# A change to a kernel

A Trainium2 kernel in raw Bass. Each change is traced through the code before it is run; then its result is given, and at the end why.

## The inputs

From the reference program:

~~~python
kernel_name = 'mk_conv_preact_d4_conv_nhwc768_r4_266d65'
~~~

The reference program's inputs, by name, type and shape:

~~~text
x: float32 [8, 32, 32, 192]
L0_conv_rope: float32 [1024, 32]
L0_conv_qkv_w: float32 [192, 576]
L0_conv_qkv_b: float32 [576]
L0_conv_proj_w: float32 [192, 192]
L0_conv_proj_b: float32 [192]
L1_conv_in_proj_w: float32 [192, 192]
L1_conv_conv_w: float32 [96, 1, 3, 3]
L1_conv_conv_b: float32 [96]
L1_conv_x_proj_w: float32 [4, 44, 96]
L1_conv_dt_projs_w: float32 [4, 96, 12]
L1_conv_dt_projs_b: float32 [4, 96]
L1_conv_A_logs: float32 [384, 16]
L1_conv_Ds: float32 [384]
L1_conv_out_norm_g: float32 [96]
L1_conv_out_norm_b: float32 [96]
L1_conv_out_proj_w: float32 [192, 96]
L2_conv_qkv_w: float32 [576, 192]
L2_conv_qkv_b: float32 [576]
L2_conv_proj_w: float32 [192, 192]
L2_conv_proj_b: float32 [192]
L2_conv_rel_pos_h: float32 [27, 16]
L2_conv_rel_pos_w: float32 [27, 16]
L3_conv_w_qkv: float32 [192, 576]
L3_conv_w_out: float32 [192, 192]
~~~

## The kernel

This version passes the check below. Parts that the changes do not touch are left out, as marked.

~~~python
from contextlib import ExitStack
import numpy as np
import concourse.bass as bass
from concourse import mybir
F32 = mybir.dt.float32
F32R = mybir.dt.float32r
BF16 = mybir.dt.bfloat16
ALU = mybir.AluOpType
ACT = mybir.ActivationFunctionType
AX = mybir.AxisListType
B, H, W, C = 8, 32, 32, 192
N = H * W
NH, HD = 12, 16
CP = 96
NC = C // CP
P = 128
NT = N // P
HF = 512
NHF = N // HF
NBUF = 4
# ... lines 21 to 31 stand in the diff
KD, NS, R = 4, 16, 12
# ... lines 33 to 35 left out
BANDS = CP // 32
# ... lines 37 to 47 stand in the diff
FR = P // W
def constants():
# ... lines 50 to 54 left out
    rot = np.zeros((CP, CP), np.float32)
# ... lines 56 to 68 left out
    far = np.where(seen, 0.0, BIG).astype(np.float32)
# ... lines 70 to 80 left out
    lo = np.zeros((QR, 1), np.float32)
# ... lines 82 to 106 stand in the diff
        self.mx_used = sem(f"{L}_mx_used")
        self.mt = sem(f"{L}_mt")
        self.nm = sem(f"{L}_nm")
        self.nm_in = sem(f"{L}_nm_in")
        self.st_ps = sem(f"{L}_st_ps")
        self.pt = sem(f"{L}_pt")
        self.pt_used = sem(f"{L}_pt_used")
# ... lines 114 to 119 stand in the diff
        self.oc = [sem(f"{L}_oc{i}") for i in range(NC)]
        self.proj_ps = sem(f"{L}_proj_ps")
        self.x_done = sem(f"{L}_x_done")
        if L == "C":
            self.rq_ps = sem(f"{L}_rq_ps")
# ... lines 125 to 134 stand in the diff
        self.z_used = sem(f"{L}_z_used")
        self.u_conv = sem(f"{L}_u_conv")
        self.u_gate = sem(f"{L}_u_gate")
        self.u = sem(f"{L}_u")
        self.dtp_ps = sem(f"{L}_dtp_ps")
        self.mag = sem(f"{L}_mag")
        self.relu = sem(f"{L}_relu")
        self.dtp_used = sem(f"{L}_dtp_used")
        self.ex = sem(f"{L}_ex")
        self.ex1 = sem(f"{L}_ex1")
        self.ln = sem(f"{L}_ln")
        self.soft = sem(f"{L}_soft")
        self.dt_hi = sem(f"{L}_dt_hi")
        self.du_hi = sem(f"{L}_du_hi")
        self.dt_lo = sem(f"{L}_dt_lo")
        self.du_lo = sem(f"{L}_du_lo")
        self.brep_ps = sem(f"{L}_brep_ps")
        self.brep = sem(f"{L}_brep")
        self.crep_ps = sem(f"{L}_crep_ps")
        self.crep = sem(f"{L}_crep")
        self.dt_ps = sem(f"{L}_dt_ps")
        self.da = sem(f"{L}_da")
        self.du_ps = sem(f"{L}_du_ps")
        self.bt = sem(f"{L}_bt")
        self.h = sem(f"{L}_h")
        self.hc = sem(f"{L}_hc")
        self.y = sem(f"{L}_y")
        self.ysb = sem(f"{L}_ysb")
        self.mean_ps = sem(f"{L}_mean_ps")
        self.sq = sem(f"{L}_sq")
        self.var_ps = sem(f"{L}_var_ps")
        self.rln = sem(f"{L}_rln")
        self.yz = sem(f"{L}_yz")
        self.out_ps = sem(f"{L}_out_ps")
def allocate(nc, ctx):
    m = Space()
    def sb(stack, name, shape, dt=F32):
        return stack.enter_context(nc.sbuf_tensor(name, shape, dt))
    def ps(name, shape):
        return ctx.enter_context(nc.psum_tensor(name, shape, F32))
    m.ring = ps("ring", [P, SLOTS, N])
    m.s1 = m.ring[:, 0, :].rearrange("p (a n) -> p a n", a=2)
    m.s2 = m.ring[:, 1:SLOTS, :]
    m.px = ps("px", [P, 2, HF])
    m.x = sb(ctx, "x", [CP, NC, N])
    m.xn = sb(ctx, "xn", [CP, NC, N])
# ... lines 181 to 188 left out
    m.ident = sb(ctx, "ident", [P, P])
# ... lines 190 to 197 stand in the diff
    for L in ATTN:
        m.w[L] = Space()
        m.w[L].qkv = sb(ctx, f"qkv_w{L}", [CP, NC, 3 * C])
# ... lines 201 to 207 stand in the diff
    m.inw = sb(ctx, "inw", [CP, NC, C])
# ... lines 209 to 223 left out
    with ExitStack() as stage:
# ... lines 225 to 228 left out
        m.near_rows = sb(stage, "near_rows", [DR - QR + MR, N], F32R)
# ... lines 230 to 232 left out
        m.rel_in = [sb(stage, f"rel_in{i}", [QR, H, H]) for i in range(2)]
# ... lines 234 to 261 stand in the diff
    with ExitStack() as scan:
# ... lines 263 to 272 left out
        m.hs = [sb(scan, f"hs{i}", [P, N]) for i in range(HSS)]
# ... lines 274 to 281 stand in the diff
    def sem(name):
        return ctx.enter_context(nc.semaphore(name))
# ... lines 284 to 287 left out
    m.rows_out = sem("rows_out")
# ... lines 289 to 303 stand in the diff
    nc.vector.drain()
    for c in range(NC):
        nc.vector.bn_aggr(m.mv[:, c, :], m.gn[:, c, :, :])
    nc.vector.drain()
# ... lines 308 to 332 stand in the diff
    return ps.rearrange("p a n -> p (a n)")
SLOTS = 3
STEPS = {"A": NT, "C": NT, "D": NT // 2}
UNITS = {L: NH * n for L, n in STEPS.items()}
# ... lines 337 to 342 stand in the diff
        queries = [(P * min(max(t - 1, 0), NT - 3), 3 * P) for t in range(NT)]
# ... lines 344 to 346 left out
def relatives(L, n):
# ... lines 348 to 351 left out
    h, left = divmod(n + 4, STEPS[L])
    return [(h, left)] if 0 < h < NH and left < 2 else []
# ... lines 354 to 361 stand in the diff
            units.append(("scores", n))
# ... lines 363 to 371 left out
def settle(eng, m):
    eng.sem_inc(m.settled, 1)
def attn_tensor(nc, pe, m, L, b):
    s, w = m.s[L], m.w[L]
# ... lines 376 to 413 stand in the diff
        i = place[unit]
        if i >= SLOTS:
            old = units[i - SLOTS]
            if old[0] == "scores":
                pe.wait_ge(s.mx_used, total * b + old[1] + 1)
            elif old[0] == "weights":
# ... lines 420 to 430 stand in the diff
            arrived(h)
        settle(pe, m)
        table = (m.relh, m.relw)[axis]
        qs = m.qs[h % NBUF]
# ... lines 435 to 438 left out
    def scores(n):
# ... lines 440 to 447 left out
        for a in range(2):
            if L == "D":
                t = 2 * i + a
                k0, nk = keys[t]
                last = nc.tensor.matmul(out[:, a * HF:a * HF + nk], m.qs[u][0:DR, t * P:(t + 1) * P],
# ... lines 453 to 459 stand in the diff
        last.then_inc(s.s_ps, 1)
    def maxima(h):
        out = claim(("maxima", h))
        pe.wait_ge(s.mx_used, total * b + steps * (h + 1))
        nc.tensor.transpose(out[0:NT, 0:P], m.mx[h % 2][:], m.ident[:]).then_inc(s.mt, 1)
    def weights(g):
        h, i = divmod(g, steps)
# ... lines 467 to 473 stand in the diff
                q0, nq = queries[t]
                last = nc.tensor.matmul(out[:, a * HF:a * HF + nq], m.ks[u][0:DR + MR, t * P:(t + 1) * P],
# ... lines 476 to 482 stand in the diff
    def seen_by(parity, f):
        return [t for t in range(parity, NT, 2) if queries[t][0] < (f + 1) * HF and sum(queries[t]) > f * HF]
# ... lines 485 to 490 stand in the diff
            t = 2 * i + parity
            q0, nq = queries[t]
            pt = m.pt[unit % PTB][:, parity * nq:(parity + 1) * nq] if L == "D" else m.pt[(unit - 1 + parity) % PTB]
            for f in range(NHF):
                lo, hi = max(q0, f * HF), min(q0 + nq, (f + 1) * HF)
                if lo < hi:
                    g, tiles = 2 * parity + f, seen_by(parity, f)
                    last = nc.tensor.matmul(m.px[32 * g:32 * g + 32, h % 2, lo - f * HF:hi - f * HF],
# ... lines 499 to 505 stand in the diff
            scores(n)
        if maxima_ready(L, n):
# ... lines 508 to 515 stand in the diff
            if L == "D" and g >= 1:
                values(*divmod(g - 1, steps))
    values(NH - 1, NT // 2 - 1)
    pe.wait_ge(s.pt, total * b + total)
    for kc in range(NC):
        pe.wait_ge(s.oc[kc], b + 1)
# ... lines 522 to 528 left out
def attn_scalar(nc, act, m, L, b):
    s, w = m.s[L], m.w[L]
    steps, total, lead = STEPS[L], UNITS[L], LEAD[L]
# ... lines 532 to 550 stand in the diff
                             by_image(m.ring[0:H, slot[("relative", h, axis)], :], axis), ACT.Copy).then_inc(s.rq_hi, 1)
    def weights(g):
        act.wait_ge(s.st_ps, total * b + g + 1)
        if g >= PTB:
            act.wait_ge(s.pt_used, total * b + g - PTB + 1)
        ps, pt = m.ring[:, slot[("weights", g)], :], m.pt[g % PTB][:]
        if L == "D":
            nq = queries[0][1]
            ps = ps.rearrange("p (a n) -> p a n", a=2)[:, :, 0:nq]
            pt = pt[:, 0:2 * nq].rearrange("p (a n) -> p a n", a=2)
        nc.scalar.activation(pt, ps, ACT.Exp, scale=1.0 if L == "C" else HD ** -0.5).then_inc(s.pt, 1)
    def outputs(h):
        act.wait_ge(s.pt_used, total * b + steps * (h + 1))
# ... lines 564 to 570 stand in the diff
# ... lines 571 to 575 left out
def attn_vector(nc, dve, m, L, b):
    s, w = m.s[L], m.w[L]
    steps, total, lead = STEPS[L], UNITS[L], LEAD[L]
# ... lines 579 to 622 stand in the diff
        hi = rq[axis * H:(axis + 1) * H, :].bitcast(F32).rearrange("p (r c) -> p r c", r=H)
        lo = rq[(axis + 2) * H:(axis + 3) * H, :].rearrange("p (r c) -> p r c", r=H)
        nc.vector.tensor_tensor(lo, by_image(m.ring[0:H, slot[("relative", h, axis)], :], axis), hi,
                                ALU.subtract).then_inc(s.rq, 1)
    def scores(n):
# ... lines 628 to 631 left out
        ps = m.ring[:, slot[("scores", n)], :]
        if L == "D":
            out = m.mx[h % 2][:, 2 * i:2 * i + 2]
            ps = ps.rearrange("p (a n) -> p a n", a=2)[:, :, 0:keys[0][1]]
        else:
            out = m.mx[h % 2][:, i:i + 1]
        nc.vector.tensor_reduce(out, ps, AX.X, ALU.max).then_inc(s.mx_used, 1)
# ... lines 639 to 673 stand in the diff
        if maxima_ready(L, n):
            negated(n // steps - 1)
# ... lines 676 to 678 left out
        if n == lead + 8 * steps:
            reciprocals(0)
# ... lines 681 to 686 stand in the diff
        psum = flat(m.s1[0:CP, :, :]) if c == 0 else m.s2[0:CP, 0, :]
        if L in BIASED:
            nc.vector.scalar_tensor_tensor(m.x[:, c, :], psum, w.pb[:, c:c + 1], m.x[:, c, :],
                                           ALU.add, ALU.add).then_inc(s.x_done, 1)
        else:
            nc.vector.tensor_tensor(m.x[:, c, :], psum, m.x[:, c, :], ALU.add).then_inc(s.x_done, 1)
# ... lines 693 to 755 stand in the diff
    def spread(c):
        sp.wait_ge(s.rd_out, 16 * (NC * b + c + 1))
        if c == 1:
            settle(sp, m)
            sp.wait_ge(s.rb_in, BACK_IN * (NC * b + 1))
# ... lines 761 to 796 stand in the diff
# ... lines 797 to 807 left out
# ... lines 808 to 814 stand in the diff
                last = nc.tensor.matmul(m.s2[0:CP, o, f * HF:(f + 1) * HF], m.inw[:, kc, o * CP:(o + 1) * CP],
                                        m.xn[:, kc, f * HF:(f + 1) * HF], start=kc == 0, stop=kc == NC - 1)
# ... lines 817 to 899 left out
        last = nc.tensor.matmul(m.s1[0:CP, f, :], m.mean[:], m.t0[:, f * HF:(f + 1) * HF], start=True, stop=True)
# ... lines 901 to 903 left out
        last = nc.tensor.matmul(m.s2[0:CP, 0, f * HF:(f + 1) * HF], m.mean[:], m.dt[:, f * HF:(f + 1) * HF],
                                start=True, stop=True)
# ... lines 906 to 933 left out
        turn = KD * b + k
# ... lines 935 to 939 left out
        turn = KD * b + k
# ... lines 941 to 994 left out
    s1 = flat(m.s1[0:CP, :, :])
# ... lines 996 to 1005 left out
        last = nc.vector.scalar_tensor_tensor(acc, m.pad[:, a // 3:a // 3 + H, a % 3:a % 3 + W],
                                              m.convw[:, a:a + 1], acc, ALU.mult, ALU.add)
# ... lines 1008 to 1086 left out
        psum = s1 if c == 0 else m.s2[0:CP, 1, :]
# ... lines 1088 to 1099 left out
def build(nc, d, out):
    ctx = ExitStack()
    nc.disable_value_cache = True
    with ctx:
# ... lines 1104 to 1106 left out
        def _(sp):
# ... lines 1108 to 1117 left out
# ... lines 1118 to 1127 stand in the diff
                sp.dma_start(dst, src).then_inc(m.const_in, 16)
# ... lines 1129 to 1137 stand in the diff
                sp.dma_start(m.cos[:], d["cos"]).then_inc(m.rope_in, 16)
                sp.dma_start(m.sin[:], d["sin"]).then_inc(m.rope_in, 16)
                for L in ATTN:
                    attn_sync(nc, sp, m, L, b)
                sp.wait_ge(m.s["D"].x_done, NC * b + NC)
                sp.dma_start(out[bass.ds(b, 1)].rearrange("a c p n -> p (a c) n"), m.x[:]) \
                    .then_inc(m.out_done, 16)
                sp.wait_ge(m.out_done, 16 * b + 16)
                settle(sp, m)
        @block.vector
# ... lines 1148 to 1155 stand in the diff
            nc.vector.tensor_copy(m.far_rows[:], m.far_in[:]).then_inc(m.rounded, 1)
            nc.vector.tensor_copy(m.near_rows[:], m.near_in[:]).then_inc(m.rounded, 1)
# ... lines 1158 to 1164 stand in the diff
            dve.wait_ge(m.a_exp, 1)
# ... lines 1166 to 1191 left out
        def _(pe):
            pe.wait_ge(m.const_in, 16 * CONSTANTS)
            for k in range(KD):
# ... lines 1195 to 1200 stand in the diff
                scan_tensor(nc, pe, m, b)
                attn_tensor(nc, pe, m, "C", b)
                attn_tensor(nc, pe, m, "D", b)
# ... lines 1204 to 1213 left out
def layout(i):
# ... lines 1215 to 1217 left out
    d["sin"], d["cos"] = np.tile(rope[0], (CP // HD, 1)), np.tile(rope[1], (CP // HD, 1))
    d["qkv_wA"], d["proj_wA"] = chunks(i["L0_conv_qkv_w"]), chunks(i["L0_conv_proj_w"])
    d["qkv_wC"], d["proj_wC"] = chunks(i["L2_conv_qkv_w"].T), chunks(i["L2_conv_proj_w"].T)
# ... lines 1221 to 1227 stand in the diff
    for n in ("h", "w"):
# ... lines 1229 to 1256 left out
~~~

## The check

Each version is built for the chip and then run in the instruction-level simulator with its race detector on. The run must end, and the outputs must be finite and agree with the reference within bounds. A version can fail by a data race, a semaphore race, a deadlock, NaN or inf, wrong values, a read of memory that it has not written, or a refusal by the build. The simulator fills memory that was never written with NaN and refuses most reads of bytes that still belong to an earlier tile. The race detector takes semaphore waits and drains, with what follows from them, as order. Queue order serves between TensorE's matmuls and transposes, except in the row-tile case below; on another engine it does not order a compute instruction's write after an earlier compute instruction's read, whatever the distance. It also counts as data races, when nothing orders them, two engines on one PSUM bank and 32-partition quadrant, reads included; two matmuls from different row tiles of one tiling mode into one bank and quadrant; and two Pool instructions in which different Q7 cores both read or both write the same 16 partitions, the cores being counted from each operand's start partition. A wait on an engine's compute instruction covers its earlier compute instructions. Most reads of SBUF or PSUM bytes last written under another tensor's name are refused, padding included.

## Change 1, to the kernel above

~~~diff
--- before.py
+++ after.py
@@ -21,11 +21,9 @@
 HC = NH // NC
 QR = 3 * HD
 TWO = (2, 1)
-THREE = (3, 2, 1)
-BR = sum(THREE) * HD
 DR = QR + 2 * W
 VC = 32
-MR, MB = 2, 3
+MR = 2
 GROUP = 6
 A_LOG_MAX = 84.0
 CONSTANTS = 41
@@ -37,11 +35,10 @@
 HSS, HCS = 3, 6
 WIN = 7
 KROWS = 10
-STORED = {"A": (16 * 6, 16 * 6), "C": (16 * 10, 16 * 6), "D": (16 * 4, 16 * 4)}
-FIRST_STORED = {L: (q // 2, k // 2) for L, (q, k) in STORED.items()}
-HEAD_IN = {"A": 16 * 2 * len(THREE), "C": 16 * (2 * len(THREE) + len(TWO)), "D": 16 * 2 * len(TWO)}
-MAX_IN = {"A": 16 * MB, "C": 16 * MB, "D": 16 * MR}
-OUT_IN = 16 * 2 * NHF
+STORED = 16 * 4
+HEAD_IN = 16 * 2 * len(TWO)
+MAX_IN = 16 * MR
+OUT_IN = 16 * NHF
 BACK_IN = 16 * HC
 ROWS_IN = 16 * 2 * NBUF
 BIG = -2.0 ** 100
@@ -82,25 +79,29 @@
     lo[2 * HD:3 * HD] = -1.0
     c["lorows"] = lo
     return c
+LAYERS = ("A", "B", "C", "D")
 ATTN = ("A", "C", "D")
 BIASED = ("A", "C")
 class Space:
     pass
 class NormSignals:
+    def __init__(self, sem):
+        self.stats = sem("stats")
+        self.stat_sums = sem("stat_sums")
+        self.var = sem("var")
+        self.rstd = sem("rstd")
+        self.xn = sem("xn")
+class AttentionSignals:
     def __init__(self, sem, L):
-        self.stats = sem(f"{L}_stats")
-        self.stat_sums = sem(f"{L}_stat_sums")
-        self.var = sem(f"{L}_var")
-        self.rstd = sem(f"{L}_rstd")
-        self.xn = sem(f"{L}_xn")
-class AttentionSignals(NormSignals):
-    def __init__(self, sem, L):
-        NormSignals.__init__(self, sem, L)
         self.qk_ps = sem(f"{L}_qk_ps")
-        self.raw = sem(f"{L}_raw")
         if L == "A":
+            self.raw = sem(f"{L}_raw")
             self.rot_ps = sem(f"{L}_rot_ps")
-        self.split = sem(f"{L}_split")
+            self.rot_used = sem(f"{L}_rot_used")
+            self.cosine = sem(f"{L}_cosine")
+            self.rotated = sem(f"{L}_rotated")
+        self.hi = sem(f"{L}_hi")
+        self.lo = sem(f"{L}_lo")
         self.v_ps = sem(f"{L}_v_ps")
         self.v_used = sem(f"{L}_v_used")
         self.s_ps = sem(f"{L}_s_ps")
@@ -114,6 +115,9 @@
         self.odd = sem(f"{L}_odd")
         self.os = sem(f"{L}_os")
         self.o_in = sem(f"{L}_o_in")
+        self.dn_in = sem(f"{L}_dn_in")
+        if L != "D":
+            self.ones_in = sem(f"{L}_ones_in")
         self.rdn = sem(f"{L}_rdn")
         self.rd_out = sem(f"{L}_rd_out")
         self.rb_in = sem(f"{L}_rb_in")
@@ -125,10 +129,9 @@
             self.rq_hi = sem(f"{L}_rq_hi")
             self.rq = sem(f"{L}_rq")
         self.stored = [sem(f"{L}_stored{i}") for i in range(2)]
-        self.heads = [sem(f"{L}_heads{i}") for i in range(2)]
-class ScanSignals(NormSignals):
+        self.heads = [sem(f"{L}_heads{i}") for i in range(NBUF)]
+class ScanSignals:
     def __init__(self, sem, L):
-        NormSignals.__init__(self, sem, L)
         self.xz_ps = sem(f"{L}_xz_ps")
         self.xh = sem(f"{L}_xh")
         self.z_gate = sem(f"{L}_z_gate")
@@ -190,8 +193,6 @@
     m.group = sb(ctx, "group", [CP, CP])
     m.mean = sb(ctx, "mean", [CP, CP])
     m.rot = sb(ctx, "rot", [CP, CP])
-    m.qb = [sb(ctx, f"qb{i}", [BR + MB, N], BF16) for i in range(NBUF)]
-    m.kb = [sb(ctx, f"kb{i}", [BR + MB, N], BF16) for i in range(NBUF)]
     m.hot = sb(ctx, "hot", [P, N], F32R)
     m.vo = sb(ctx, "vo", [P, NT, NH, VC])
     m.w = {}
@@ -201,7 +202,7 @@
         m.w[L].proj = sb(ctx, f"proj_w{L}", [CP, NC, C])
         if L in BIASED:
             m.w[L].qkb = sb(ctx, f"qk_b{L}", [CP, 4])
-            m.w[L].vb = sb(ctx, f"v_b{L}", [P, 2, NH, HD])
+            m.w[L].vb = sb(ctx, f"v_b{L}", [CP, NC])
             m.w[L].pb = sb(ctx, f"proj_b{L}", [CP, NC])
     m.relh = sb(ctx, "relh", [QR, H, H], F32R)
     m.relw = sb(ctx, "relw", [QR, W, W], F32R)
@@ -234,28 +235,25 @@
     attn = ExitStack()
     m.qs = [sb(attn, f"qs{i}", [DR + MR, N], F32R) for i in range(NBUF)]
     m.ks = [sb(attn, f"ks{i}", [DR + MR, N], F32R) for i in range(NBUF)]
-    with ExitStack() as split:
-        m.cos = sb(split, "cos", [CP, N])
-        m.sin = sb(split, "sin", [CP, N])
-        m.raw = [sb(split, f"raw{i}", [CP, N]) for i in range(2)]
-        m.ra = sb(split, "ra", [CP, N])
-        m.rs = sb(split, "rs", [CP, N])
-        m.hi = [sb(split, f"hi{i}", [CP, N], F32R) for i in range(2)]
-        m.lo = [sb(split, f"lo{i}", [CP, N], F32R) for i in range(2)]
-        m.part = [sb(split, f"part{i}", [CP, 3, N], BF16) for i in range(2)]
-    with ExitStack() as heads:
-        m.pt = [sb(heads, f"pt{i}", [P, N]) for i in range(PTB)]
-        m.rq = [sb(heads, f"rq{i}", [P, N], F32R) for i in range(NBUF)]
-        m.odd = [sb(heads, f"odd{i}", [64, HF]) for i in range(2)]
-        m.os = [sb(heads, f"os{i}", [64, HF]) for i in range(2)]
-        m.ocm = sb(heads, "ocm", [CP, NC, N])
-        m.rb = sb(heads, "rb", [CP, NC, N])
-        m.dn = [sb(heads, f"dn{i}", [NT * HC, P]) for i in range(NC)]
-        m.rdn = [sb(heads, f"rdn{i}", [NT * HC, P]) for i in range(NC)]
-        m.mx = [sb(heads, f"mx{i}", [P, NT]) for i in range(2)]
-        m.nm = sb(heads, "nm", [NT, MR, P], F32R)
-        m.nb = sb(heads, "nb", [NT, MB, P], BF16)
-        m.nr = sb(heads, "nr", [NT, P])
+    m.pt = [sb(attn, f"pt{i}", [P, N]) for i in range(PTB)]
+    m.rq = [sb(attn, f"rq{i}", [P, N], F32R) for i in range(NBUF)]
+    m.odd = [sb(attn, f"odd{i}", [64, HF]) for i in range(2)]
+    m.os = [sb(attn, f"os{i}", [64, HF]) for i in range(2)]
+    m.dn = [sb(attn, f"dn{i}", [NT * HC, P]) for i in range(NC)]
+    m.rdn = [sb(attn, f"rdn{i}", [NT * HC, P]) for i in range(NC)]
+    m.mx = [sb(attn, f"mx{i}", [P, NT]) for i in range(2)]
+    m.nm = sb(attn, "nm", [NT, MR, P], F32R)
+    m.raw = [sb(attn, f"raw{i}", [CP, N]) for i in range(2)]
+    m.hi = [sb(attn, f"hi{i}", [CP, N], F32R) for i in range(2)]
+    m.lo = [sb(attn, f"lo{i}", [CP, N], F32R) for i in range(2)]
+    with ExitStack() as early:
+        m.cos = sb(early, "cos", [CP, N])
+        m.sin = sb(early, "sin", [CP, N])
+        m.ra = [sb(early, f"ra{i}", [CP, N]) for i in range(2)]
+        m.rs = sb(early, "rs", [CP, N])
+    with ExitStack() as late:
+        m.ocm = sb(late, "ocm", [CP, NC, N])
+        m.rb = sb(late, "rb", [CP, NC, N])
     attn.close()
     with ExitStack() as conv:
         m.pad = sb(conv, "pad", [CP, H + 2, W + 2])
@@ -274,8 +272,7 @@
         m.hc = [sb(scan, f"hc{i}", [P, N]) for i in range(HCS)]
     m.qd = nc.dram_tensor("q_split", (2, C, N), F32, kind="Internal").ap()
     m.kd = nc.dram_tensor("k_split", (2, C, N), F32, kind="Internal").ap()
-    m.qp = nc.dram_tensor("q_parts", (3, C, N), BF16, kind="Internal").ap()
-    m.kp = nc.dram_tensor("k_parts", (3, C, N), BF16, kind="Internal").ap()
+    m.one = nc.dram_tensor("one_rows", (MR, N), F32, kind="Internal").ap()
     m.far = nc.dram_tensor("far_rounded", (DR - QR, N), F32, kind="Internal").ap()
     m.near = nc.dram_tensor("near_rounded", (DR - QR + MR, N), F32, kind="Internal").ap()
     m.rd = nc.dram_tensor("reciprocals", (NC, NT * HC, P), F32, kind="Internal").ap()
@@ -289,15 +286,17 @@
     m.rows_in = sem("rows_in")
     m.a_exp = sem("a_exp")
     m.wdt_ps = sem("wdt_ps")
+    m.vb_ps = sem("vb_ps")
     m.x_in = sem("x_in")
     m.rope_in = sem("rope_in")
     m.settled = sem("settled")
     m.out_done = sem("out_done")
+    m.norm = NormSignals(sem)
     m.s = {L: AttentionSignals(sem, L) for L in ATTN}
     m.s["B"] = ScanSignals(sem, "B")
     return m
 def norm_vector(nc, dve, m, L, b):
-    s = m.s[L]
+    s, turn = m.norm, len(LAYERS) * b + LAYERS.index(L)
     for c in range(NC):
         for f in range(NHF):
             nc.vector.bn_stats(m.gn[:, c, f, :], m.x[:, c, f * HF:(f + 1) * HF])
@@ -308,25 +307,25 @@
     nc.vector.tensor_tensor(m.gt[:], m.mv[:, :, 0], m.mv[:, :, 0], ALU.mult)
     nc.vector.drain()
     nc.vector.tensor_tensor(m.mv[:, :, 1], m.mv[:, :, 1], m.gt[:], ALU.add).then_inc(s.stats, 1)
-    dve.wait_ge(s.stat_sums, b + 1)
+    dve.wait_ge(s.stat_sums, turn + 1)
     nc.vector.tensor_copy(m.gs[:], m.px[0:CP, 1, 0:2 * NC].rearrange("p (c s) -> p c s", c=NC))
     nc.vector.drain()
     nc.vector.tensor_tensor(m.gt[:], m.gs[:, :, 0], m.gs[:, :, 0], ALU.mult)
     nc.vector.drain()
     nc.vector.tensor_tensor(m.gv[:], m.gs[:, :, 1], m.gt[:], ALU.subtract).then_inc(s.var, 1)
-    dve.wait_ge(s.rstd, b + 1)
+    dve.wait_ge(s.rstd, turn + 1)
     for c in range(NC):
         nc.vector.tensor_scalar(m.xn[:, c, :], m.x[:, c, :], m.gs[:, c, 0:1], m.gr[:, c:c + 1],
                                 ALU.subtract, ALU.mult).then_inc(s.xn, 1)
 def norm_scalar(nc, act, m, L, b):
-    s = m.s[L]
-    act.wait_ge(s.var, b + 1)
+    s, turn = m.norm, len(LAYERS) * b + LAYERS.index(L)
+    act.wait_ge(s.var, turn + 1)
     nc.scalar.activation(m.gl[:], m.gv[:], ACT.Ln, bias=m.eps[:, 0:1])
     nc.scalar.drain()
     nc.scalar.activation(m.gr[:], m.gl[:], ACT.Exp, scale=-0.5).then_inc(s.rstd, 1)
 def norm_tensor(nc, pe, m, L, b):
-    s = m.s[L]
-    pe.wait_ge(s.stats, b + 1)
+    s, turn = m.norm, len(LAYERS) * b + LAYERS.index(L)
+    pe.wait_ge(s.stats, turn + 1)
     nc.tensor.matmul(m.px[0:CP, 1, 0:2 * NC], m.group[:], m.mv[:].rearrange("p c s -> p (c s)"),
                      start=True, stop=True).then_inc(s.stat_sums, 1)
 def flat(ps):
@@ -337,6 +336,11 @@
 LEAD = {"A": 13, "C": 13, "D": 8}
 PTB = 4
 JOBS = [(0, 0), (1, 0), (0, 1), (1, 1)]
+VTILES = 4
+LATE = {2: ("tokens", 0), 4: ("tokens", 1), 6: ("job", 2), 8: ("rotated", 2), 9: ("job", 3), 11: ("rotated", 3)}
+def late(L, n):
+    unit = LATE.get(n)
+    return [unit] if unit and (L == "A" or unit[0] != "rotated") else []
 def spans(L):
     if L == "D":
         keys = [(W * min(max(FR * t - WIN // 2, 0), H - KROWS), W * KROWS) for t in range(NT)]
@@ -354,8 +358,9 @@
 def maxima_ready(L, n):
     return n % STEPS[L] == 0 and 0 < n <= UNITS[L]
 def ring(L):
-    units = []
+    units = [("job", 0), ("job", 1)] + ([("rotated", 0), ("rotated", 1)] if L == "A" else [])
     for n in range(UNITS[L] + LEAD[L]):
+        units += late(L, n)
         for h, axis in relatives(L, n):
             units.append(("relative", h, axis))
         if n < UNITS[L]:
@@ -376,38 +381,6 @@
     keys, queries = spans(L)
     steps, total, lead = STEPS[L], UNITS[L], LEAD[L]
     norm_tensor(nc, pe, m, L, b)
-    pe.wait_ge(s.xn, NC * b + NC)
-    for i, (which, c) in enumerate(JOBS):
-        if i >= 2:
-            pe.wait_ge(s.raw, 4 * b + i - 1)
-        for f in range(NHF):
-            for kc in range(NC):
-                last = nc.tensor.matmul(
-                    m.s2[0:CP, i % 2, f * HF:(f + 1) * HF],
-                    w.qkv[:, kc, which * C + c * CP:which * C + (c + 1) * CP],
-                    m.xn[:, kc, f * HF:(f + 1) * HF], start=kc == 0, stop=kc == NC - 1)
-        last.then_inc(s.qk_ps, 1)
-        if L == "A":
-            pe.wait_ge(s.raw, 4 * b + i + 1)
-            if i >= 1:
-                pe.wait_ge(s.split, 4 * b + i)
-            for f in range(NHF):
-                last = nc.tensor.matmul(m.s1[0:CP, f, :], m.rot[:], m.raw[i % 2][:, f * HF:(f + 1) * HF],
-                                        start=True, stop=True)
-            last.then_inc(s.rot_ps, 1)
-    for i in range(NT // 2):
-        if i < 2:
-            pe.wait_ge(s.raw, 4 * b + i + 3)
-        else:
-            pe.wait_ge(s.v_used, 4 * b + i - 1)
-        for a in range(2):
-            t = 2 * i + a
-            for kc in range(NC):
-                last = nc.tensor.matmul(m.s2[:, i % 2, a * C:(a + 1) * C], m.xn[:, kc, t * P:(t + 1) * P],
-                                        w.qkv[:, kc, 2 * C:3 * C], start=kc == 0, stop=kc == NC - 1)
-        last.then_inc(s.v_ps, 1)
-    pe.wait_ge(s.split, 4 * b + 4)
-    pe.wait_ge(s.v_used, 4 * b + 4)
     units = ring(L)
     place = {unit: i for i, unit in enumerate(units)}
     def claim(unit):
@@ -420,11 +393,45 @@
                 pe.wait_ge(s.pt, total * b + old[1] + 1)
             elif old[0] == "maxima":
                 pe.wait_ge(s.nm, NH * b + old[1] + 1)
+            elif old[0] == "tokens":
+                pe.wait_ge(s.v_used, 2 * b + old[1] + 1)
+            elif old[0] == "rotated":
+                pe.wait_ge(s.rot_used, 4 * b + old[1] + 1)
+            elif old[0] == "job" and L == "A":
+                pe.wait_ge(s.raw, 4 * b + old[1] + 1)
+            elif old[0] == "job":
+                pe.wait_ge(s.lo, 4 * b + old[1] + 1)
             else:
                 pe.wait_ge(s.rq, 2 * (NH * b + old[1]) + old[2] + 1)
         return m.ring[:, i % SLOTS, :]
+    def job(i):
+        which, c = JOBS[i]
+        out = claim(("job", i))
+        for f in range(NHF):
+            for kc in range(NC):
+                last = nc.tensor.matmul(
+                    out[0:CP, f * HF:(f + 1) * HF],
+                    w.qkv[:, kc, which * C + c * CP:which * C + (c + 1) * CP],
+                    m.xn[:, kc, f * HF:(f + 1) * HF], start=kc == 0, stop=kc == NC - 1)
+        last.then_inc(s.qk_ps, 1)
+    def rotated(i):
+        out = claim(("rotated", i))
+        pe.wait_ge(s.raw, 4 * b + i + 1)
+        for f in range(NHF):
+            last = nc.tensor.matmul(out[0:CP, f * HF:(f + 1) * HF], m.rot[:], m.raw[i % 2][:, f * HF:(f + 1) * HF],
+                                    start=True, stop=True)
+        last.then_inc(s.rot_ps, 1)
+    def tokens(i):
+        out = claim(("tokens", i))
+        for a in range(VTILES):
+            t = VTILES * i + a
+            at = a // 2 * HF + a % 2 * C
+            for kc in range(NC):
+                last = nc.tensor.matmul(out[:, at:at + C], m.xn[:, kc, t * P:(t + 1) * P],
+                                        w.qkv[:, kc, 2 * C:3 * C], start=kc == 0, stop=kc == NC - 1)
+        last.then_inc(s.v_ps, 1)
     def arrived(h):
-        pe.wait_ge(s.heads[h % 2], HEAD_IN[L] * (NH // 2 * b + h // 2 + 1))
+        pe.wait_ge(s.heads[h % NBUF], HEAD_IN * (NH // NBUF * b + h // NBUF + 1))
     def relative(h, axis):
         out = claim(("relative", h, axis))
         if axis == 0:
@@ -453,7 +460,7 @@
                                         m.ks[u][0:DR, k0:k0 + nk], start=True, stop=True)
             else:
                 q, half = slice(i * P, (i + 1) * P), slice(a * HF, (a + 1) * HF)
-                last = nc.tensor.matmul(out[:, half], m.qb[u][0:BR, q], m.kb[u][0:BR, half],
+                last = nc.tensor.matmul(out[:, half], m.qs[u][0:QR, q], m.ks[u][0:QR, half],
                                         start=True, stop=L == "A")
                 if L == "C":
                     last = nc.tensor.matmul(out[:, half], m.rq[u][:, q], m.hot[:, half], start=False, stop=True)
@@ -467,7 +474,7 @@
         out = claim(("weights", g))
         u = h % NBUF
         if i == 0:
-            pe.wait_ge(s.nm_in, MAX_IN[L] * (NH * b + h + 1))
+            pe.wait_ge(s.nm_in, MAX_IN * (NH * b + h + 1))
         for a in range(2):
             if L == "D":
                 t = 2 * i + a
@@ -476,7 +483,8 @@
                                         m.qs[u][0:DR + MR, q0:q0 + nq], start=True, stop=True)
             else:
                 k, half = slice(i * P, (i + 1) * P), slice(a * HF, (a + 1) * HF)
-                last = nc.tensor.matmul(out[:, half], m.kb[u][:, k], m.qb[u][:, half], start=True, stop=L == "A")
+                last = nc.tensor.matmul(out[:, half], m.ks[u][0:QR + MR, k], m.qs[u][0:QR + MR, half],
+                                        start=True, stop=L == "A")
                 if L == "C":
                     last = nc.tensor.matmul(out[:, half], m.hot[:, k], m.rq[u][:, half], start=False, stop=True)
         last.then_inc(s.st_ps, 1)
@@ -485,6 +493,8 @@
     def values(h, i):
         unit = steps * h + (i if L == "D" else 2 * i + 1)
         pe.wait_ge(s.pt, total * b + unit + 1)
+        if h == 0:
+            pe.wait_ge(s.v_used, 2 * b + (2 * i + 1) // VTILES + 1)
         if i == 0 and h >= 2:
             pe.wait_ge(s.os, NH * b + h - 1)
         for parity in range(2):
@@ -499,7 +509,22 @@
                                             m.vo[:, t, h, :], pt[:, lo - q0:hi - q0], start=t == tiles[0],
                                             stop=t == tiles[-1], skip_group_check=True)
         last.then_inc(s.pt_used, 1 if L == "D" else 2)
+    pe.wait_ge(m.norm.xn, NC * (len(LAYERS) * b + LAYERS.index(L) + 1))
+    for i in range(2):
+        job(i)
+    if L == "A":
+        for i in range(2):
+            rotated(i)
+    if L == "D":
+        pe.wait_ge(m.rows_in, ROWS_IN * b + ROWS_IN)
     for n in range(total + lead):
+        for kind, i in late(L, n):
+            if kind == "tokens":
+                tokens(i)
+            if kind == "job":
+                job(i)
+            if kind == "rotated":
+                rotated(i)
         for h, axis in relatives(L, n):
             relative(h, axis)
         if n < total:
@@ -508,8 +533,8 @@
             maxima(n // steps - 1)
         if n >= lead:
             g = n - lead
-            if g == 0 and L == "D":
-                pe.wait_ge(m.rows_in, ROWS_IN * b + ROWS_IN)
+            if g == 0 and L != "D":
+                pe.wait_ge(s.ones_in, 16 * NBUF * (b + 1))
             if L != "D" and g % 2 == 1 and g >= 3:
                 values(*divmod(g // 2 - 1, steps // 2))
             weights(g)
@@ -532,19 +557,33 @@
     slot = slots(L)
     _, queries = spans(L)
     norm_scalar(nc, act, m, L, b)
-    for i, (which, c) in enumerate(JOBS):
+    def raw(i):
+        which, c = JOBS[i]
         act.wait_ge(s.qk_ps, 4 * b + i + 1)
         if i >= 2:
-            act.wait_ge(s.split, 4 * b + i - 1)
-        scale = HD ** -0.5 if L == "C" and which == 1 else 1.0
-        if L in BIASED:
-            nc.scalar.activation(m.raw[i % 2][:], m.s2[0:CP, i % 2, :], ACT.Identity,
-                                 bias=w.qkb[:, 2 * which + c:2 * which + c + 1], scale=scale).then_inc(s.raw, 1)
+            act.wait_ge(s.lo, 4 * b + i - 1)
+        nc.scalar.activation(m.raw[i % 2][:], m.ring[0:CP, slot[("job", i)], :], ACT.Identity,
+                             bias=w.qkb[:, 2 * which + c:2 * which + c + 1]).then_inc(s.raw, 1)
+    def high(i):
+        which, c = JOBS[i]
+        if i >= 2:
+            act.wait_ge(s.stored[i % 2], STORED * b + STORED // 2)
+        if L == "A":
+            act.wait_ge(s.rotated, 4 * b + i + 1)
+            nc.scalar.activation(m.hi[i % 2][:], m.raw[i % 2][:], ACT.Copy).then_inc(s.hi, 1)
         else:
-            nc.scalar.activation(m.raw[i % 2][:], m.s2[0:CP, i % 2, :], ACT.Copy).then_inc(s.raw, 1)
-    if L == "C":
-        for i in range(2):
-            act.wait_ge(s.stored[i], STORED[L][i] * (b + 1))
+            act.wait_ge(s.qk_ps, 4 * b + i + 1)
+            ps = m.ring[0:CP, slot[("job", i)], :]
+            if L in BIASED:
+                nc.scalar.activation(m.hi[i % 2][:], ps, ACT.Identity,
+                                     bias=w.qkb[:, 2 * which + c:2 * which + c + 1]).then_inc(s.hi, 1)
+            else:
+                nc.scalar.activation(m.hi[i % 2][:], ps, ACT.Copy).then_inc(s.hi, 1)
+    def tokens(i):
+        act.wait_ge(s.v_ps, 2 * b + i + 1)
+        ps = m.ring[:, slot[("tokens", i)], :].rearrange("p (a n) -> p a n", a=2)[:, :, 0:2 * C]
+        out = m.vo[:, VTILES * i:VTILES * (i + 1), :, :].rearrange("p (a t) h d -> p a (t h) d", a=2)[:, :, :, 0:HD]
+        nc.scalar.activation(out, ps.rearrange("p a (t d) -> p a t d", d=HD), ACT.Copy).then_inc(s.v_used, 1)
     def relative(h, axis):
         act.wait_ge(s.rq_ps, 2 * (NH * b + h) + axis + 1)
         nc.scalar.activation(m.rq[h % NBUF][axis * H:(axis + 1) * H, :].rearrange("p (r c) -> p r c", r=H),
@@ -564,7 +603,22 @@
         if h >= 2:
             act.wait_ge(s.os, NH * b + h - 1)
         nc.scalar.activation(m.odd[h % 2][:], m.px[64:P, h % 2, :], ACT.Copy).then_inc(s.odd, 1)
+    if L == "A":
+        for i in range(2):
+            raw(i)
+    for i in range(2):
+        high(i)
     for n in range(total + lead):
+        for kind, i in late(L, n - 1):
+            if kind == "rotated":
+                high(i)
+        for kind, i in late(L, n):
+            if kind == "tokens":
+                tokens(i)
+            if kind == "job" and L == "A":
+                raw(i)
+            if kind == "job" and L != "A":
+                high(i)
         for h, axis in relatives(L, n):
             relative(h, axis)
         if n >= lead:
@@ -579,44 +633,30 @@
     slot = slots(L)
     keys, _ = spans(L)
     norm_vector(nc, dve, m, L, b)
-    if L == "A":
-        dve.wait_ge(m.rope_in, 32 * b + 32)
-    for i, (which, c) in enumerate(JOBS):
-        dve.wait_ge(s.raw, 4 * b + i + 1)
-        src = m.raw[i % 2]
+    def rotated(i):
+        nc.vector.drain()
+        if i == 0:
+            dve.wait_ge(m.rope_in, 32 * b + 32)
+        dve.wait_ge(s.rot_ps, 4 * b + i + 1)
+        nc.vector.tensor_tensor(m.rs[:], m.ring[0:CP, slot[("rotated", i)], :], m.sin[:], ALU.mult) \
+            .then_inc(s.rot_used, 1)
+        nc.vector.drain()
+        dve.wait_ge(s.cosine, 4 * b + i + 1)
+        nc.vector.tensor_tensor(m.raw[i % 2][:], m.ra[i % 2][:], m.rs[:], ALU.add).then_inc(s.rotated, 1)
+    def low(i):
+        which, c = JOBS[i]
+        dve.wait_ge(s.hi, 4 * b + i + 1)
+        if i >= 2:
+            dve.wait_ge(s.stored[i % 2], STORED * b + STORED // 2)
+        hi, lo = m.hi[i % 2][:].bitcast(F32), m.lo[i % 2][:]
         if L == "A":
-            nc.vector.tensor_tensor(m.ra[:], src[:], m.cos[:], ALU.mult)
-            dve.wait_ge(s.rot_ps, 4 * b + i + 1)
-            nc.vector.tensor_tensor(m.rs[:], flat(m.s1[0:CP, :, :]), m.sin[:], ALU.mult)
-            nc.vector.drain()
-            nc.vector.tensor_tensor(src[:], m.ra[:], m.rs[:], ALU.add)
-            nc.vector.drain()
-        if i >= 2:
-            dve.wait_ge(s.stored[i % 2], STORED[L][i % 2] * b + FIRST_STORED[L][i % 2])
-        if L != "A" and not (L == "C" and which == 1):
-            nc.vector.tensor_copy(m.hi[i % 2][:], src[:])
-            nc.vector.drain()
-            last = nc.vector.tensor_tensor(m.lo[i % 2][:], src[:], m.hi[i % 2][:].bitcast(F32), ALU.subtract)
-        if L != "D":
-            part = m.part[i % 2]
-            nc.vector.tensor_copy(part[:, 0, :], src[:])
-            nc.vector.drain()
-            nc.vector.tensor_tensor(src[:], src[:], part[:, 0, :], ALU.subtract)
-            nc.vector.drain()
-            nc.vector.tensor_copy(part[:, 1, :], src[:])
-            nc.vector.drain()
-            last = nc.vector.tensor_tensor(part[:, 2, :], src[:], part[:, 1, :], ALU.subtract)
-        last.then_inc(s.split, 1)
-    for i in range(NT // 2):
-        dve.wait_ge(s.v_ps, 4 * b + i + 1)
-        for a in range(2):
-            dst = m.vo[:, 2 * i + a, :, 0:HD]
-            psum = m.s2[:, i % 2, a * C:(a + 1) * C].rearrange("p (h d) -> p h d", h=NH)
-            if L in BIASED:
-                last = nc.vector.tensor_tensor(dst, psum, w.vb[:, a, :, :], ALU.add)
-            else:
-                last = nc.vector.tensor_copy(dst, psum)
-        last.then_inc(s.v_used, 1)
+            nc.vector.tensor_tensor(lo, m.raw[i % 2][:], hi, ALU.subtract).then_inc(s.lo, 1)
+        elif L == "C":
+            nc.vector.scalar_tensor_tensor(lo, m.ring[0:CP, slot[("job", i)], :],
+                                           w.qkb[:, 2 * which + c:2 * which + c + 1], hi,
+                                           ALU.add, ALU.subtract).then_inc(s.lo, 1)
+        else:
+            nc.vector.tensor_tensor(lo, m.ring[0:CP, slot[("job", i)], :], hi, ALU.subtract).then_inc(s.lo, 1)
     def relative(h, axis):
         dve.wait_ge(s.rq_hi, 2 * (NH * b + h) + axis + 1)
         rq = m.rq[h % NBUF]
@@ -639,35 +679,40 @@
     def negated(h):
         dve.wait_ge(s.mt, NH * b + h + 1)
         if h >= 1:
-            dve.wait_ge(s.nm_in, MAX_IN[L] * (NH * b + h))
+            dve.wait_ge(s.nm_in, MAX_IN * (NH * b + h))
         mt = m.ring[0:NT, slot[("maxima", h)], 0:P]
-        if L == "D":
-            nc.vector.tensor_scalar(m.nm[:, 0, :], mt, -1.0, None, ALU.mult)
-            nc.vector.drain()
-            nc.vector.scalar_tensor_tensor(m.nm[:, 1, :], mt, -1.0, m.nm[:, 0, :].bitcast(F32),
-                                           ALU.mult, ALU.subtract).then_inc(s.nm, 1)
-        else:
-            nc.vector.tensor_scalar(m.nb[:, 0, :], mt, -1.0, None, ALU.mult)
-            nc.vector.drain()
-            nc.vector.scalar_tensor_tensor(m.nr[:], mt, -1.0, m.nb[:, 0, :], ALU.mult, ALU.subtract)
-            nc.vector.drain()
-            nc.vector.tensor_copy(m.nb[:, 1, :], m.nr[:])
-            nc.vector.drain()
-            nc.vector.tensor_tensor(m.nb[:, 2, :], m.nr[:], m.nb[:, 1, :], ALU.subtract).then_inc(s.nm, 1)
+        nc.vector.tensor_scalar(m.nm[:, 0, :], mt, -1.0, None, ALU.mult)
+        nc.vector.drain()
+        nc.vector.scalar_tensor_tensor(m.nm[:, 1, :], mt, -1.0, m.nm[:, 0, :].bitcast(F32),
+                                       ALU.mult, ALU.subtract).then_inc(s.nm, 1)
     def outputs(h):
         dve.wait_ge(s.odd, NH * b + h + 1)
         if h >= 2:
             dve.wait_ge(s.o_in, OUT_IN * (NH * b + h - 1))
+            dve.wait_ge(s.dn_in, OUT_IN * (NH * b + h - 1))
         nc.vector.tensor_tensor(m.os[h % 2][:], m.px[0:64, h % 2, :], m.odd[h % 2][:], ALU.add).then_inc(s.os, 1)
     def reciprocals(c):
-        dve.wait_ge(s.o_in, OUT_IN * (NH * b + HC * (c + 1)))
+        dve.wait_ge(s.dn_in, OUT_IN * (NH * b + HC * (c + 1)))
         nc.vector.reciprocal(m.rdn[c][:], m.dn[c][:]).then_inc(s.rdn, 1)
+    if L == "A":
+        for i in range(2):
+            rotated(i)
+    for i in range(2):
+        low(i)
     for n in range(total + lead):
         for h, axis in relatives(L, n):
             if h == 0:
                 relative(h, axis)
         if n < total:
             scores(n)
+        for kind, i in late(L, n - 1):
+            if kind == "rotated":
+                low(i)
+        for kind, i in late(L, n):
+            if kind == "rotated":
+                rotated(i)
+            if kind == "job" and L != "A":
+                low(i)
         for h, axis in relatives(L, n):
             if h > 0:
                 relative(h, axis)
@@ -681,6 +726,7 @@
     outputs(NH - 1)
     reciprocals(1)
     dve.wait_ge(s.rb_in, BACK_IN * (NC * b + NC))
+    dve.wait_ge(s.o_in, OUT_IN * (NH * b + NH))
     nc.vector.tensor_tensor(m.ocm[:, 1, :], m.ocm[:, 1, :], m.rb[:, 1, :], ALU.mult).then_inc(s.oc[1], 1)
     for c in range(NC):
         dve.wait_ge(s.proj_ps, NC * b + c + 1)
@@ -693,63 +739,65 @@
     nc.vector.drain()
 def attn_pool(nc, pool, m, L, b):
     s = m.s[L]
-    pool.wait_ge(s.rb_in, BACK_IN * (NC * b + 1))
-    nc.gpsimd.tensor_tensor(m.ocm[:, 0, :], m.ocm[:, 0, :], m.rb[:, 0, :], ALU.mult).then_inc(s.oc[0], 1)
+    def cosine(i):
+        pool.wait_ge(s.raw, 4 * b + i + 1)
+        if i >= 2:
+            pool.wait_ge(s.rotated, 4 * b + i - 1)
+        nc.gpsimd.tensor_tensor(m.ra[i % 2][:], m.raw[i % 2][:], m.cos[:], ALU.mult).then_inc(s.cosine, 1)
+    if L == "A":
+        pool.wait_ge(m.rope_in, 32 * b + 32)
+        for i in range(4):
+            cosine(i)
+    for h in range(NH):
+        c, i = divmod(h, HC)
+        pool.wait_ge(s.os, NH * b + h + 1)
+        if h >= 1:
+            pool.wait_ge(s.o_in, OUT_IN * (NH * b + h))
+        settle(pool, m)
+        for f in range(NHF):
+            nc.gpsimd.dma_start(m.ocm[HD * i:HD * (i + 1), c, f * HF:(f + 1) * HF],
+                                m.os[h % 2][32 * f:32 * f + HD, :]).then_inc(s.o_in, 16)
+        if h == NH - 2:
+            pool.wait_ge(s.rb_in, BACK_IN * (NC * b + 1))
+            nc.gpsimd.tensor_tensor(m.ocm[:, 0, :], m.ocm[:, 0, :], m.rb[:, 0, :], ALU.mult).then_inc(s.oc[0], 1)
 def attn_sync(nc, sp, m, L, b):
     s = m.s[L]
     steps, total = STEPS[L], UNITS[L]
-    def split(i, which, c):
-        sp.wait_ge(s.split, 4 * b + i + 1)
+    def split(i):
+        which, c = JOBS[i]
         rows = slice(c * CP, (c + 1) * CP)
-        if L == "D" or (L == "C" and which == 0):
-            for part, src in enumerate((m.hi, m.lo)):
-                sp.dma_start((m.qd, m.kd)[which][part, rows, :], src[i % 2][:].bitcast(F32)) \
-                    .then_inc(s.stored[i % 2], 16)
-        if L != "D":
-            for part in range(3):
-                sp.dma_start((m.qp, m.kp)[which][part, rows, :], m.part[i % 2][:, part, :]) \
-                    .then_inc(s.stored[i % 2], 16)
+        sp.wait_ge(s.hi, 4 * b + i + 1)
+        sp.dma_start((m.qd, m.kd)[which][0, rows, :], m.hi[i % 2][:].bitcast(F32)).then_inc(s.stored[i % 2], 16)
+        sp.wait_ge(s.lo, 4 * b + i + 1)
+        sp.dma_start((m.qd, m.kd)[which][1, rows, :], m.lo[i % 2][:].bitcast(F32)).then_inc(s.stored[i % 2], 16)
     def load(h):
         u, row = h % NBUF, h * HD
-        if L == "D":
-            todo = [(m.qs, m.qd, TWO, "q"), (m.ks, m.kd, TWO, "k")]
-        else:
-            todo = [(m.qb, m.qp, THREE, "q"), (m.kb, m.kp, THREE, "k")]
-        if L == "C":
-            todo.append((m.qs, m.qd, TWO, "q"))
-        for dst, src, counts, side in todo:
+        for dst, src, side in ((m.qs, m.qd, "q"), (m.ks, m.kd, "k")):
             r = 0
-            for part, n in enumerate(counts):
-                to = dst[u][r * HD:(r + n) * HD, :]
+            for part, n in enumerate(TWO):
                 if side == "q":
                     parts = src[0:n, row:row + HD, :]
                 else:
                     parts = src[part:part + 1, row:row + HD, :].broadcast_to([n, HD, N])
-                if src in (m.qd, m.kd):
-                    to = to.bitcast(F32)
-                sp.dma_start(to, parts).then_inc(s.heads[h % 2], 16)
+                sp.dma_start(dst[u][r * HD:(r + n) * HD, :].bitcast(F32), parts).then_inc(s.heads[u], 16)
                 r += n
     def maxima(h):
         sp.wait_ge(s.nm, NH * b + h + 1)
         u = h % NBUF
-        for r in range(MR if L == "D" else MB):
-            if L == "D":
-                dst, src = m.qs[u][DR + r:DR + r + 1, :].bitcast(F32), m.nm[:, r, :].bitcast(F32)
-            else:
-                dst, src = m.qb[u][BR + r:BR + r + 1, :], m.nb[:, r, :]
+        first = DR if L == "D" else QR
+        for r in range(MR):
+            dst, src = m.qs[u][first + r:first + r + 1, :].bitcast(F32), m.nm[:, r, :].bitcast(F32)
             sp.dma_start(dst.rearrange("r (t n) -> r t n", t=NT), src).then_inc(s.nm_in, 16)
-    def store(h):
+    def denominators(h):
         sp.wait_ge(s.os, NH * b + h + 1)
         if h >= 1:
             settle(sp, m)
-            sp.wait_ge(s.o_in, OUT_IN * (NH * b + h))
+            sp.wait_ge(s.dn_in, OUT_IN * (NH * b + h))
         c, i = divmod(h, HC)
         for f in range(NHF):
-            o = m.os[h % 2][32 * f:32 * f + HD, :]
-            sp.dma_start(m.ocm[HD * i:HD * (i + 1), c, f * HF:(f + 1) * HF], o).then_inc(s.o_in, 16)
             total_row = m.os[h % 2][32 * f + HD:32 * f + HD + 1, :].rearrange("r (t n) -> r t n", t=NT // 2)
             rows = slice(NT * i + NT // 2 * f, NT * i + NT // 2 * (f + 1))
-            sp.dma_start(m.dn[c][rows, :], total_row).then_inc(s.o_in, 16)
+            sp.dma_start(m.dn[c][rows, :], total_row).then_inc(s.dn_in, 16)
     def back(c):
         sp.wait_ge(s.rdn, NC * b + c + 1)
         sp.dma_start(m.rd[c], m.rdn[c][:]).then_inc(s.rd_out, 16)
@@ -761,36 +809,40 @@
         for i in range(HC):
             src = m.rd[c:c + 1, NT * i:NT * (i + 1), :].rearrange("c t n -> c (t n)").broadcast_to([HD, N])
             sp.dma_start(m.rb[HD * i:HD * (i + 1), c, :], src).then_inc(s.rb_in, 16)
+    if L != "D":
+        sp.wait_ge(m.norm.stats, len(LAYERS) * b + LAYERS.index(L) + 1)
+        for u in range(NBUF):
+            sp.dma_start(m.ks[u][QR:QR + MR, :].bitcast(F32), m.one).then_inc(s.ones_in, 16)
     for i in range(2):
-        split(i, *JOBS[i])
+        split(i)
     for i in range(2):
-        sp.wait_ge(s.stored[i], STORED[L][i] * b + FIRST_STORED[L][i])
-    load(0)
+        sp.wait_ge(s.stored[i], STORED * b + STORED // 2)
+    for u in range(NBUF):
+        load(u)
+    maxima(0)
     for i in range(2, 4):
-        split(i, *JOBS[i])
-    load(1)
-    for h in (2, 3):
-        sp.wait_ge(s.heads[h % 2], HEAD_IN[L] * (NH // 2 * b + 1))
-        load(h)
-    for i in range(2):
-        sp.wait_ge(s.stored[i], STORED[L][i] * (b + 1))
-    maxima(0)
+        split(i)
     for h in range(NH):
         if h + 1 < NH:
             maxima(h + 1)
         if h >= 1:
-            store(h - 1)
+            denominators(h - 1)
         if h == NH - 3:
             back(0)
         if h == NH - 2:
             spread(0)
-        if L == "C" and 2 <= h < 2 + NBUF:
-            sp.dma_start(m.qs[h - 2][QR:DR, :].bitcast(F32), m.far).then_inc(m.rows_in, 16)
-            sp.dma_start(m.ks[h - 2][QR:DR + MR, :].bitcast(F32), m.near).then_inc(m.rows_in, 16)
+        if h == HC - NBUF:
+            for i in range(2):
+                sp.wait_ge(s.stored[i], STORED * (b + 1))
         if h + NBUF < NH:
             sp.wait_ge(s.st_ps, total * b + steps * (h + 1))
             load(h + NBUF)
-    store(NH - 1)
+        elif L == "C":
+            u = h % NBUF
+            sp.wait_ge(s.st_ps, total * b + steps * (h + 1))
+            sp.dma_start(m.qs[u][QR:DR, :].bitcast(F32), m.far).then_inc(m.rows_in, 16)
+            sp.dma_start(m.ks[u][QR:DR + MR, :].bitcast(F32), m.near).then_inc(m.rows_in, 16)
+    denominators(NH - 1)
     back(1)
     spread(1)
 TILES = KD * NG
@@ -808,7 +860,7 @@
 def scan_tensor(nc, pe, m, b):
     s = m.s["B"]
     norm_tensor(nc, pe, m, "B", b)
-    pe.wait_ge(s.xn, NC * b + NC)
+    pe.wait_ge(m.norm.xn, NC * (len(LAYERS) * b + LAYERS.index("B") + 1))
     for o in range(2):
         for f in range(NHF):
             for kc in range(NC):
@@ -1118,10 +1170,8 @@
             for L in ATTN:
                 loads += [(m.w[L].qkv[:], d[f"qkv_w{L}"]), (m.w[L].proj[:], d[f"proj_w{L}"])]
                 if L in BIASED:
-                    vb = d[f"qkv_b{L}"]
                     loads += [(m.w[L].qkb[:], d[f"qk_b{L}"]), (m.w[L].pb[:], d[f"proj_b{L}"]),
-                              (m.w[L].vb[:].rearrange("p a h d -> p a (h d)"),
-                               bass.AP(vb.tensor, 2 * C, [[0, P], [0, 2], [1, C]]))]
+                              (m.w[L].vb[:], d[f"v_b{L}"])]
             for i in range(2):
                 loads += [(m.rel_in[i][r * HD:(r + 1) * HD], d[("rel_h", "rel_w")[i]]) for r in range(3)]
             for dst, src in loads:
@@ -1129,9 +1179,10 @@
             assert len(loads) == CONSTANTS
             sp.wait_ge(m.rounded, 2)
             sp.dma_start(m.far, m.far_rows[:].bitcast(F32)).then_inc(m.rows_out, 16)
+            sp.dma_start(m.one, m.near_rows[DR - QR:DR - QR + MR, :].bitcast(F32)).then_inc(m.rows_out, 16)
             sp.dma_start(m.near, m.near_rows[:].bitcast(F32)).then_inc(m.rows_out, 16)
             sp.wait_ge(m.const_ready, 1)
-            sp.wait_ge(m.rows_out, 32)
+            sp.wait_ge(m.rows_out, 48)
             with sp.Fori(0, B) as b:
                 sp.dma_start(m.x[:], d["x"][bass.ds(b, 1)].rearrange("a c p n -> p (a c) n")) \
                     .then_inc(m.x_in, 16)
@@ -1148,8 +1199,6 @@
         def _(dve):
             nc.vector.memset(m.eps[:], 1e-5)
             nc.vector.memset(m.vo[:, :, :, HD:VC], 1.0)
-            for u in range(NBUF):
-                nc.vector.memset(m.kb[u][BR:BR + MB, :], 1.0)
             dve.wait_ge(m.const_in, 16 * CONSTANTS)
             nc.vector.tensor_scalar(m.arow[:], m.arow[:], A_LOG_MAX, None, ALU.min).then_inc(m.a_log, 1)
             nc.vector.tensor_copy(m.hot[:], m.hot_in[:])
@@ -1158,7 +1207,12 @@
             nc.vector.tensor_copy(m.spread[:], m.spread_in[:])
             dve.wait_ge(m.wdt_ps, 1)
             nc.vector.tensor_copy(m.wdt[:], m.px[0:CP, 0, 0:KD * CP].rearrange("p (k c) -> p k c", k=KD))
+            dve.wait_ge(m.vb_ps, 1)
+            for i, L in enumerate(BIASED):
+                nc.vector.tensor_tensor(m.w[L].pb[:], m.px[0:CP, 1, NC * i:NC * (i + 1)], m.w[L].pb[:], ALU.add)
             nc.vector.tensor_scalar(m.w["C"].qkb[:, 2:4], m.w["C"].qkb[:, 2:4], HD ** -0.5, None, ALU.mult)
+            nc.vector.tensor_scalar(m.w["C"].qkv[:, :, C:2 * C], m.w["C"].qkv[:, :, C:2 * C], HD ** -0.5, None,
+                                    ALU.mult)
             nc.vector.tensor_reduce(m.gt[:, 0:1], m.dskip[:], AX.X, ALU.add)
             nc.vector.drain()
             nc.vector.tensor_scalar(m.diag[:], m.ident[0:CP, 0:CP], m.gt[:, 0:1], None, ALU.mult)
@@ -1195,6 +1249,13 @@
                 last = nc.tensor.matmul(m.px[0:CP, 0, k * CP:(k + 1) * CP], m.xdtw[:, k, :], m.dtw[:, k, :],
                                         start=True, stop=True)
             last.then_inc(m.wdt_ps, 1)
+            for i, L in enumerate(BIASED):
+                for c in range(NC):
+                    for kc in range(NC):
+                        last = nc.tensor.matmul(m.px[0:CP, 1, NC * i + c:NC * i + c + 1],
+                                                m.w[L].proj[:, kc, c * CP:(c + 1) * CP], m.w[L].vb[:, kc:kc + 1],
+                                                start=kc == 0, stop=kc == NC - 1)
+            last.then_inc(m.vb_ps, 1)
             pe.wait_ge(m.const_ready, 1)
             with pe.Fori(0, B) as b:
                 attn_tensor(nc, pe, m, "A", b)
@@ -1221,7 +1282,7 @@
     d["qkv_wD"], d["proj_wD"] = chunks(i["L3_conv_w_qkv"]), chunks(i["L3_conv_w_out"])
     for L, n in (("A", "L0"), ("C", "L2")):
         qkv_b = i[f"{n}_conv_qkv_b"]
-        d[f"qkv_b{L}"] = qkv_b
+        d[f"v_b{L}"] = qkv_b[2 * C:3 * C].reshape(NC, CP).T
         d[f"qk_b{L}"] = qkv_b[0:2 * C].reshape(4, CP).T
         d[f"proj_b{L}"] = i[f"{n}_conv_proj_b"].reshape(NC, CP).T
     at = np.arange(H)[:, None] - np.arange(H)[None, :] + H - 1
~~~

### Trace

1. Hunks in order.
- Constants: THREE, BR and MB go; STORED=64, HEAD_IN=64, MAX_IN=32, OUT_IN=32.
- Signals: one shared `m.norm`; new `hi`, `lo`, `rot_used`, `cosine`, `rotated`, `dn_in`, `ones_in`; `heads` grows from two to four.
- Allocation: `qb`, `kb`, `part`, `nb` go; `vb` becomes [CP, NC]; within the attention stack only `early` (cos, sin, ra, rs) and `late` (ocm, rb) share bytes.
- DRAM: `m.one` replaces `qp`, `kp`.
- Norm waits count `turn`.
- Ring: jobs, rotations and value tiles become ring units, some issued inside the loop by `LATE`.
- TensorE: f32r operands with K=48 or 50.
- ScalarE: raw, high, tokens. VectorE: rotated, low. Pool: cosine, and the ocm DMAs. SP: split, load, ones, denominators.
- Preamble: v bias folded into `pb`, C's k weights scaled.

2. Does the space hold? Attention becomes qs+ks 32, pt 16, rq 16, odd+os 8, dn+rdn 2, nm 1, raw/hi/lo 24, early 20: about 119 KiB, against about 92 before. Removing qb, kb (16) and most of vb (3) offsets 19 of the 27. Printed permanent tensors are about 62 KiB, so about 181 of the roughly 208 usable that the Trainium skill's "SBUF — State Buffer" page gives. The left-out allocations prevent a full total; nothing printed overflows.

3. Norm counts. A, b=0: turn 0, stats wait 1, xn wait 2. B: turn 1, xn wait 4. D, b=7: turn 31, xn wait 64. VectorE gives one `stats` and two `xn` increments per layer, four layers per trip. These agree.

4. Ring for A: j0 j1 r0 r1 s0 s1 t0 s2 s3 t1 s4 s5 j2 s6 s7 r2 s8 m0 j3 s9 s10 r3 s11 s12 s13 w0. With SLOTS=3, r1 takes j0's slot and waits `raw`>=1; s0 waits `raw`>=2; s1 waits `rot_used`>=1; t0 waits `rot_used`>=2; t1 waits t0's `v_used`; j3 waits r2; s10 waits `nm`; r3 waits `raw`>=4. `ring` and the TensorE loop both place late units, then relatives, scores, maxima, weights. In C and D a job's slot is read by ScalarE and then VectorE; `low` waits `hi`, and the claim waits `lo`, so both reads are covered and the two engines never meet in that bank.

5. Can A's rotation deadlock? At n=6 TensorE does j2 and ScalarE raw(2), which needs `lo`>=1, given by low(0) before the loop. At n=8 TensorE does rotated(2), and VectorE does scores(8), rotated(2), then negated(0). Pool's cosine(2) needs `raw`>=3 and `rotated`>=1. At n=9 ScalarE does high(2) and raw(3); VectorE does scores(9), whose ring claim needs only finished work, then low(2). n=11 and n=12 repeat this for 3. No cycle.

6. SP runs `maxima(0)` before `split(2)`. Could head 0's maxima need the second stores? `nm` for head 0 comes at n=8 (n=4 in D). High(2) and low(2) wait `STORED * b + STORED // 2` = 32, which the first hi and lo stores alone supply, and SP has already waited for it. In D, split(3) ends after low(3) at n=9, while head 1's weights start at n=12, so maxima(1) is issued in time. Load(6) comes at h=2, where `if h == HC - NBUF` waits 64 on both semaphores. Load(h+4) waits head h's `st_ps`, reached at n=8h+20, before scores of h+4 at 8h+32. It closes.

7. Semaphore counts. Each load is four DMAs, 64 on `heads[u]`; head 11 waits 64*(3b+3) on heads[3]. Each later hi store can exist only after `hi` was raised behind the 32 wait, so 32 cannot be made from it. `o_in` has two DMAs per head from Pool, `dn_in` two from SP; each issuer waits for its previous head. `outputs(h)` waits both for h-2 before rewriting `os`. No partial mix meets a wait.

8. Buffer reuse in rotation. `raw` is overwritten by VectorE only after `rot_ps` (TensorE read) and `cosine` (Pool read). `ra[i%2]` is rewritten by Pool after `rotated` counts i-1, the use of i-2. `rs` has a drain at the start of `rotated` and another before its read. The next raw(i) waits `lo` of i-2, behind `hi` and every other reader.

9. Does late ocm overwrite cos or sin while A still reads them? Pool first issues its cosines, the last of which rotated(3) waits for through `cosine`, then waits `os` from VectorE, issued after rotated(3) in VectorE's program. A wait on an engine's compute instruction covers its earlier compute instructions. The next trip loads cos after D's `x_done`. No read of foreign bytes: heads 0..11 fill all 96 rows of both ocm columns, and `rb` is filled by spread.

10. The ones rows. `m.one` copies near_rows 64:66 into DRAM, and SP waits `rows_out` 48, three DMAs. These are the rows that D multiplies with `nm`; their content is built in left-out lines, but D needs ones there. In A and C they go to ks 48:50 after `stats`, which follows the previous layer's last x update; for C that follows scan's use of the bytes. TensorE waits `ones_in` 64*(b+1) before weights(0). In C the far and near rows return for heads 8..11, after each one's last `st_ps`; that is 8 DMAs, 128 = ROWS_IN, and D waits for them before scoring.

11. Values. `tokens` writes tiles at columns 0, 192, 512, 704; the view [P,2,24,16] maps them to vo tiles 4i..4i+3 in order. Accumulation groups in a bank close before the next start, and the "PSUM — Partial Sum Buffer" page says a start clears bits, not data. values(0,2) waits `v_used` 2b+2. The v bias is dropped from vo and enters as proj.T @ vb in `pb`; softmax weights sum to one after the reciprocal, so this is equal. C's k: weight columns C:2C and the bias are both scaled by 1/4, and Exp uses 1.0. The q hi,lo,hi against k hi,hi,lo split is the one D uses.

12. Preamble PSUM. The vb products go to px bank 1 while VectorE may read bank 0 for wdt: separate banks. VectorE waits `vb_ps`, and TensorE next writes bank 1 after `const_ready` and `stats`. `tensor_tensor` has one PSUM input and one SBUF input. Constants stay three per biased layer, so 41 holds.

13. Pool's multiply of ocm[:,0] at h=10. Before it, `o_in` for ten heads is waited, so heads 0..5 have landed; in-flight DMAs write column 1. `rb_in` needs spread(0), which SP issues at h=10 after denominators(9), needing no later Pool work. VectorE waits all `o_in` before column 1.

14. Weighing: no printed line leaves a race, cycle or unwritten read. The riskiest new access is ocm over A's cos/sin bytes, closed by `pool.wait_ge(s.os, NH * b + h + 1)`. Residual risk lies in unseen allocations and scan lines. The forecast is a pass.

Verdict before the run: it passes the check (chance of passing: 80 in 100).

### Result

The version passed the check. It also gave the right result on a Trainium2 chip.

## Why change 1 passed

A near version failed with a data race:

~~~text
RaceCondition: Single-core race (core 0)
WRITE(rs) without proper synchronization with prior op READ(rs) which is DVE instruction #34, but this WRITE is only synchronized with DVE instructions through #33.
Prior Instruction I-1633 : DVE TensorTensor wait:S[A_cosine]>=R[DVE_tmp_1630] out=[dt.float32@raw0_set:[[1024, 96], [1, 1024]]] in=[dt.float32@ra0_set:[[1024, 96], [1, 1024]], dt.float32@rs_set:[[1024, 96], [1, 1024]]] op=AluOpType.add  update:S[A_rotated]++1
[cut]
~~~

From that version to this one:

~~~diff
--- before.py
+++ after.py
@@ -635,4 +635,7 @@
     norm_vector(nc, dve, m, L, b)
     def rotated(i):
+        nc.vector.drain()
+        if i == 0:
+            dve.wait_ge(m.rope_in, 32 * b + 32)
         dve.wait_ge(s.rot_ps, 4 * b + i + 1)
         nc.vector.tensor_tensor(m.rs[:], m.ring[0:CP, slot[("rotated", i)], :], m.sin[:], ALU.mult) \
@@ -693,5 +696,4 @@
         nc.vector.reciprocal(m.rdn[c][:], m.dn[c][:]).then_inc(s.rdn, 1)
     if L == "A":
-        dve.wait_ge(m.rope_in, 32 * b + 32)
         for i in range(2):
             rotated(i)
~~~

The easiest place to break is the single scratch buffer `rs`. Layer A runs `rotated(0)` and `rotated(1)` back to back on VectorE. Each call writes `rs` from the ring, drains, then reads it in the add into `raw`. So the write in `rotated(1)` follows the read in `rotated(0)`, and both are on one engine.

The rule comes from the check as stated: outside TensorE, queue order does not order a compute instruction's write after an earlier compute instruction's read; waits and drains do. The wait on `rot_ps` covers TensorE's work, which for i=1 depends on ScalarE's `raw`, not on the earlier add. The drain inside `rotated` stands before the add, so it does not cover that add.

The near version lacked the leading drain. Its message names the prior read of `rs` as I-1633, the add writing `raw0` from `ra0` and `rs`, which is `rotated(0)`. The rewrite was ordered only through DVE instruction #33, and the read is #34. The writer's id is cut; it is likely the multiply of `rotated(1)`.

Here `nc.vector.drain()` opens `rotated`, after the previous call's add and before the next write. Moving the `rope_in` wait into `i == 0` still puts it before the first read of `sin`, and does not cure the race. This version passed, and was right on a chip. The near version on a chip: not run.

The trace in hindsight. The forecast was right. Step 8 decided it: "`rs` has a drain at the start of `rotated` and another before its read". The closing step ranked ocm over the cos and sin bytes as the riskiest access; the near run shows `rs` was the nearer danger. The space doubt in step 2 and the content of the ones rows in step 10 rested on left-out lines; the pass settles both for this version.

To carry over. When a VectorE helper with one scratch buffer is called back to back, check that a drain, or a wait that covers that read, stands between the previous call's last read of that buffer and the next call's write; a drain between write and read inside the call does not cover it.
